# A change to a kernel

A Trainium2 kernel in raw Bass. Each change is traced through the code before it is run; then its result is given, and at the end why.

## The inputs

From the reference program:

~~~python
kernel_name = 'mk_conv_preact_d2_conv_nchw192_cf5e6d'
~~~

The reference program's inputs, by name, type and shape:

~~~text
x: float32 [16, 192, 56, 56]
L0_conv_Wk: float32 [192, 192]
L0_conv_Wv: float32 [192, 192]
L0_conv_Wr: float32 [192, 192]
L0_conv_Wo: float32 [192, 192]
L0_conv_ln_g: float32 [192]
L0_conv_ln_b: float32 [192]
L0_conv_w_decay: float32 [192]
L0_conv_u: float32 [192]
L1_conv_g1: float32 [192]
L1_conv_b1: float32 [192]
L1_conv_g2: float32 [192]
L1_conv_b2: float32 [192]
L1_conv_W_in_x: float32 [384, 192]
L1_conv_W_in_z: float32 [384, 192]
L1_conv_conv_w_f: float32 [384, 4]
L1_conv_conv_b_f: float32 [384]
L1_conv_W_xproj_f: float32 [44, 384]
L1_conv_W_dt_f: float32 [384, 12]
L1_conv_dt_bias_f: float32 [384]
L1_conv_A_log_f: float32 [384, 16]
L1_conv_D_f: float32 [384]
L1_conv_conv_w_b: float32 [384, 4]
L1_conv_conv_b_b: float32 [384]
L1_conv_W_xproj_b: float32 [44, 384]
L1_conv_W_dt_b: float32 [384, 12]
L1_conv_dt_bias_b: float32 [384]
L1_conv_A_log_b: float32 [384, 16]
L1_conv_D_b: float32 [384]
L1_conv_W_out: float32 [192, 384]
L1_conv_b_out: float32 [192]
~~~

## The kernel

This version passes the check below. Parts that the changes do not touch are left out, as marked.

~~~python
from contextlib import ExitStack
import concourse.bass as bass
from concourse import mybir
F32 = mybir.dt.float32
ALU = mybir.AluOpType
ACT = mybir.ActivationFunctionType
B, C, L = 16, 192, 3136
CP, CJ = 96, 2
T, NC = 448, 7
EJ = 3
NS = 16
R = 12
CLAMP = 30.0
NI = 2 * NC
NP = NS // 2
PER = EJ * NP
Q = NI * PER
# ... lines 18 to 30 stand in the diff
        self.e, self.at = e, {}
    def wait_ge(self, sem, value):
        if value > self.at.get(sem.num, 0):
            self.e.wait_ge(sem, value)
            self.at[sem.num] = value
def ch(c):
    return slice(c * T, (c + 1) * T)
def rev(ap, s):
    return ap[:, ::-1] if s else ap
def side_schedule():
    pe, act, dve, pool, sp = [], [], [], [], []
    def conv(i, e, t):
        if (i, e) == (0, 0):
            dve.append((t, "cd", i, e))
        else:
            pe.append((t, "cv", i, e))
        act.extend([(t + 1.9, "c1", i, e), (t + 2.6, "c2", i, e), (t + 3.2, "c3", i, e), (t + 3.9, "c4", i, e)])
        dve.append((t + 4.6, "xc", i, e))
    def step_size(i, e, t):
        pe.append((t, "t", i, e))
        act.extend([(t + 1, "t1", i, e), (t + 2, "t2", i, e), (t + 2.6, "t3", i, e)])
# ... lines 52 to 67 stand in the diff
        act.extend([(t + 2, "z1", i, e), (t + 2.7, "z2", i, e), (t + 3.3, "z3", i, e), (t + 4, "z4", i, e)])
# ... lines 69 to 75 stand in the diff
            pe += [(t - 0.2, "n1", i, 0), (t + 2.1, "n2", i, 0)]
            act += [(t + 1.9, "nq", i, 0), (t + 3.0, "nr", i, 0), (t + 4.6, "xh", i, 0)]
            if i:
                pool += [(t + 3.4, "nm", i, 0)]
            else:
                dve += [(t + 1.9, "nq", i, 0), (t + 3.4, "nm", i, 0)]
            sp += [(t + 5, "nw", i, 0), (t + 8, "xw", i, 0)]
            for e, (u, v) in enumerate(((4.2, 6.4), (4.3, 7.4), (6.2, 11))):
                pe.append((t + u, "x", i, e))
                act.append((t + u + 1.2, "xe", i, e))
                conv(i, e, t + v)
            project(i, t + 15.6, (1.2, 1.7, 4.7), 1.2)
        else:
            sp += [(t - 8, "xl", i, 0), (t + 9, "nl", i, 0)]
# ... lines 90 to 95 stand in the diff
            for k in range(CJ):
                o = t + 2 * PER + (4, 6)[k]
                pe.append((o, "o", i, k))
                dve.append((o + 1.5, "ou", i, k))
            sp.append((o + 2.5, "out", i, 0))
            sp.append((t + PER + 4, "yl", i, 0))
        for e in range(EJ):
            t = NP * (EJ * i + e + 1) + LAG - 1
            if not s:
                act.append((t + 0.9, "ye", i, e))
            else:
                dve.append((t + 1.5, "ye", i, e))
        if not s:
            sp.append((t + 1.5, "ys", i, 0))
    sp += [(PER * (NC - 2) + 13, "dg", 1, 0), (PER * (NI - 2) + 13, "dg", 0, 0)]
    dve += [(PER * (i + 2) + 12 if i < NI - 2 else Q + 5, "st", CHUNK[i][1], 0) for i in range(NC, NI - 1)]
    plans = [sorted(p, key=lambda a: a[0]) for p in (pe, act, dve, pool, sp)]
    jobs, used = {}, {}
    for k, (t, name, i, e) in enumerate(a for a in plans[0] if a[1] != "dp"):
        banks = WBANK if t >= -10 else [*WBANK, 0, 1, 2, 3]
        b = banks[k % len(banks)]
        jobs[name, i, e] = (k, b, used.get(b, 0))
        used[b] = used.get(b, 0) + 1
        if t < -10:
            first = dict(used)
    jobs["cv", 0, 0] = (None, DUBANK, 0)
    return plans, jobs, first
class Steps:
# ... lines 124 to 132 left out
def build(nc, d, ctx):
    def sb(name, shape, dt=F32):
        return ctx.enter_context(nc.sbuf_tensor(name, shape, dt))
    def sem(name):
        return ctx.enter_context(nc.semaphore(name))
    ident = sb("ident", [128, 128])
# ... lines 139 to 154 left out
    Am = [sb(f"A{s}", [128, 2 * EJ, NP]) for s in range(2)]
# ... lines 156 to 158 left out
    zero = sb("zero", [128, EJ, 3])
# ... lines 160 to 167 left out
    arena = sb("arena", [128, arena_n])
    ps = ctx.enter_context(nc.psum_tensor("ps", [128, 8, 512], F32))
    s_ld = [sem(f"x_loaded{c}") for c in range(NC)]
    cd = nc.dram_tensor("bc_rows", (2, 2 * NS, T), F32, kind="Internal").ap()
# ... lines 172 to 177 stand in the diff
    loads = [
        (ident, d["c_ident"]), (grp, d["c_grp"]), (rep, d["c_rep"]), (ones, d["c_ones"]),
        (w0[:, :, 0:C], d["wk"]), (w0[:, :, C:2 * C], d["wv"]), (w0[:, :, 2 * C:3 * C], d["wr"]),
        (wo[0], d["wo0"]), (wo[1], d["wo1"]), (lnv, d["lnv"]), (wuv[:, :, 0:2], d["wuv"]), (bout, d["b_out"]),
# ... lines 182 to 184 left out
        loads += [(xpw[s], d[f"xpw{s}"]), (wdt[s], d[f"wdt{s}"]), (Am[s], d[f"alog{s}"]),
                  (vece[s][:, 0:3, :], d[f"vece{s}"]), (tap[:, s, :], d[f"tap{s}"])]
    s_w = sem("weights_loaded")
    s_we = sem("weights_exp")
# ... lines 189 to 194 stand in the diff
        def _(e):
            for dst, src in loads:
                e.dma_start(dst[:], src).then_inc(s_w, 16)
            for c in range(NC):
# ... lines 199 to 208 stand in the diff
            e.activation(wuv[:, :, 2], wuv[:, :, 0], ACT.Exp).then_inc(s_we, 1)
            for s in range(2):
                e.activation(Am[s][:, :, :], Am[s][:, :, :], ACT.Exp).then_inc(s_we, 1)
            e.wait_ge(s_wv, 3)
            e.activation(wuv[:, :, 3], wuv[:, :, 3], ACT.Exp).then_inc(s_we, 1)
        @blk.vector
        def _(e):
# ... lines 216 to 233 left out
            e.memset(eps[:, :], 1e-5)
            e.memset(half[:, :], -0.6931471805599453)
            for s in range(2):
                e.tensor_scalar(Am[s][:, :, :], Am[s][:, :, :], -1.0, None, ALU.mult, ALU.bypass)
# ... lines 238 to 243 stand in the diff
                    e.wait_ge(s_wd, 32)
                for j in range(EJ):
                    for k in range(4):
                        m = e.tensor_scalar(diag[:, j, k, :], ident[:, :], tap[:, s, 4 * j + k:4 * j + k + 1], None,
# ... lines 248 to 254 left out
        def _(e):
# ... lines 256 to 266 left out
    class Norm:
        def __init__(self, ph, banks):
            self.v, self.t, self.a = sem(ph + "_stat_vec"), sem(ph + "_stat_sum"), sem(ph + "_stat_exp")
# ... lines 270 to 287 left out
        def scalar(self, e, w, base):
# ... lines 289 to 291 left out
            e.activation(gs[:, 4, :], gs[:, 3, :], ACT.Exp, scale=-0.5).then_inc(self.a, 1)
    at = [0]
    def take(*shape, parts=128, phase=None):
        if phase is not None:
            at[0] += (phase - at[0]) % 4
        n = 1
        for s in shape:
            n *= s
        o = at[0]
        at[0] += n
        assert at[0] <= arena_n, at[0]
        v = arena[0:parts, o:o + n]
        if len(shape) == 2:
            v = v.rearrange("p (a b) -> p a b", a=shape[0])
        elif len(shape) == 3:
            v = v.rearrange("p (a b c) -> p a b c", a=shape[0], b=shape[1])
        return v
# ... lines 309 to 331 left out
    b_ag, b_in, b_ws, b_bm, b_bi = (sem("b_" + k) for k in ("aggr", "init", "scaled", "bias_sum", "bias"))
    b_k, b_v, b_kv, b_o, b_ed, b_s2, b_s1, b_eb, b_ea = (sem("b_" + k) for k in
                                                         ("k", "v", "kcopy", "max", "edge", "db", "da", "eb", "ea"))
    b_bv, b_sc, b_dn, b_ca, b_ln, b_iv, b_tn, b_nw, b_y = (sem("b_" + k) for k in
                                                           ("bv", "scan", "dennum", "carry", "ln", "inv", "newt",
                                                            "newton", "y"))
    b_r, b_r1, b_r2, b_r3, b_rg = (sem("b_" + k) for k in ("recept", "rrelu", "rexp", "rln", "gate"))
    b_ha, b_h, b_mn, b_hc, b_sq, b_vr, b_rl, b_rs, b_hn, b_op, b_xo = (
        sem("b_" + k) for k in ("hadd", "h", "mean", "cent", "sq", "var", "rln2", "rsq", "hn", "out", "x"))
    b_hx, b_hv = sem("b_hadd_v"), sem("b_h_v")
    b_xb, b_t, b_xa = sem("b_x_biased"), sem("b_out_scaled"), sem("b_x_added")
    s_sw = [sem(f"y_swapped{s}") for s in range(MID + 1)]
# ... lines 344 to 415 left out
    def layer0_vector(e):
        w = Waits(e)
        for k in range(3):
            e.memset(Ot[:, 2 * k, 0:1], -1e38).then_inc(b_in, 1)
            e.memset(bq[:, k, 0:T1 + 1:T1], 0.0).then_inc(b_in, 1)
# ... lines 421 to 435 left out
        def side(g):
            for name, n, k in steps.due(g):
# ... lines 438 to 450 left out
                if name == "hc":
                    w.wait_ge(b_mn, n + 1)
                    e.tensor_tensor(ha, ha, o, ALU.subtract).then_inc(b_hc, 1)
                    e.tensor_tensor(hm, hm, rev(o[late_rows, :], f), ALU.subtract).then_inc(b_hc, 1)
                if name == "hn":
                    w.wait_ge(b_rs, n + 1)
                    e.tensor_tensor(ha, ha, o, ALU.mult).then_inc(b_hn, 1)
                    e.tensor_tensor(hm, hm, rev(o[late_rows, :], f), ALU.mult).then_inc(b_hn, 1)
# ... lines 459 to 471 left out
        for U in range(ROUNDS):
# ... lines 473 to 491 left out
            if 0 <= u < NU:
# ... lines 493 to 495 left out
                e.scalar_tensor_tensor(bq[:, u % 3, T1 + 1:2 * T1], ps[:, VB, 0:T], bi[:, u % 3 // 2:u % 3 // 2 + 1],
                                       bq[:, u % 3, 1:T1], ALU.add, ALU.mult).then_inc(b_bv, 1)
# ... lines 498 to 514 left out
        for _ in range(n):
            e.matmul(ps[:, b, 0:3 * 128], ident[:, :], skipd[:, 0, :, :].rearrange("p a b -> p (a b)"), start=True, stop=True)
    def layer0_tensor(e):
        w = Waits(e)
        n0.tensor(e, w, 2)
        def product(b, m, s, t):
            f, r = x1[:, :, ch(s)], x1[:, :, ch(NC - 1 - s)]
            o = C * m
            for i in range(CJ):
                last = dict(start=i == 0, stop=i == 1)
                if t == 0:
                    k = e.matmul(ps[:, b, 0:T], ws[:, i, o:o + 128], f[:, i, :], **last)
                if t == 1:
                    k = e.matmul(ps[:, b, 0:T], ws[:, i, o:o + 128], rev(r[:, i, :], 1), **last)
                if t == 2:
                    e.matmul(ps[0:64, b, 0:T], ws[:, i, o + 128:o + C], f[:, i, :], **last)
                    k = e.matmul(ps[64:128, b, 0:T], ws[:, i, o + 128:o + C], rev(r[:, i, :], 1), **last)
            return k
        def keys(u):
            w.wait_ge(b_kv, u)
            product(KB, 0, *divmod(u, 3)).then_inc(b_k, 1)
        steps = Steps(plan0_pe)
        def side(g):
            for name, n, k in steps.due(g):
                if name == "r":
# ... lines 540 to 542 left out
                    product(JB[n % 2], 2, s, t).then_inc(b_r, 1)
                    continue
                two = (n, n + 1) if n else (n,)
# ... lines 546 to 610 left out
        for U in range(ROUNDS):
# ... lines 612 to 614 left out
            if U < NU:
                w.wait_ge(b_bv, U)
                product(VB, 1, *divmod(U, 3)).then_inc(b_v, 1)
# ... lines 618 to 620 left out
    def layer0_scalar(e):
# ... lines 622 to 624 left out
        def copy(u):
            w.wait_ge(b_k, u + 1)
            w.wait_ge(b_s2, u - 1)
            e.activation(kk[:, u % 2, :], ps[:, KB, 0:T], ACT.Copy).then_inc(b_kv, 1)
        steps = Steps(plan0_act)
        def side(g):
            for name, n, k in steps.due(g):
                o = ps[:, JB[n % 2], 0:T] if name in ("r1", "r2") else stat(n)
                if name == "r1":
# ... lines 634 to 636 left out
                    e.activation(o, o, ACT.Exp, scale=-1.0, bias=CLAMP).then_inc(b_r2, 1)
                if name == "r2":
# ... lines 639 to 641 left out
                    e.activation(sg[:, n, :], o, ACT.Exp, scale=-1.0, bias=half[:, :]).then_inc(b_rg, 1)
# ... lines 643 to 654 left out
                if name == "rs":
# ... lines 656 to 658 left out
                    e.activation(rd[:, n - 3, :] if n > 2 else o, o, ACT.Exp, scale=-0.5).then_inc(b_rs, 1)
        copy(0)
        for U in range(ROUNDS):
# ... lines 662 to 664 left out
            if 0 <= u < NU:
# ... lines 666 to 669 left out
                e.activation(rc[:, u % 2, :], rc[:, u % 2, :], ACT.Exp, scale=-1.0).then_inc(b_iv, 1)
            side(U - 0.5)
            if U < NU:
                s, t = divmod(U, 3)
                if U + 3 < NU:
                    w.wait_ge(b_o, U + 1)
                    w.wait_ge(b_s1, U - 2)
                    e.activation(Ot[:, 2 * t + 1 - s % 2, 0:1], Ot[:, 2 * t + s % 2, T:T1], ACT.Copy).then_inc(b_ed, 1)
                w.wait_ge(b_s2, U + 1)
                b = bq[:, t, 1:T1]
                e.activation(b, b, ACT.Exp).then_inc(b_eb, 1)
# ... lines 681 to 685 left out
            if 0 <= u < NU - 3:
                w.wait_ge(b_sc, u + 1)
                e.activation(bq[:, u % 3, 0:T1 + 1:T1], atile(u)[:, T:2 * T1:T1], ACT.Copy).then_inc(b_ca, 1)
# ... lines 689 to 740 left out
    nrm = take(2, CJ * T, parts=CP)
    xh = [take(EJ, T + 3) for _ in range(2)]
    xc = take(NXC, T, phase=0)
    dt = take(NDT, T, phase=2)
# ... lines 745 to 752 stand in the diff
    pr = take(NPR, 2 * T)
    yf = take(EJ, T)
    gy = take(EJ, T)
    gz = take(EJ, T, phase=2)
    zs = take(T, phase=0)
    car = take(2 * EJ, NP)
    tmp = gz[0:CP, :, :]
    plans, jobs, first = side_schedule()
    plan_pe, plan_act, plan_dve, plan_pool, plan_sp = plans
    n1 = Norm("c", (5, 6))
    c_ex, c_rs, c_bv, c_bp, c_sc, c_ca, c_mc, c_sm, c_ya, c_yv = (
        sem("c_" + k) for k in ("decay", "reset", "bprod_v", "bprod_p", "scan", "carry", "mulc", "sum", "yfwd", "ybwd"))
    c_wt, c_cd = sem("c_job"), sem("c_conv_v")
    c_wf = [sem(f"c_free{b}") for b in range(8)]
    c_ns, c_nc, c_nq, c_nr, c_nm = (sem("c_" + k) for k in ("nsc", "ncen", "nsq", "nrs", "nrm"))
    c_pad, c_xh, c_c1, c_c2, c_c3, c_c4 = (sem("c_" + k) for k in ("pad", "halo", "crel", "cexp", "cln", "csig"))
    c_t1, c_t2, c_t3, c_du, c_dp = (sem("c_" + k) for k in ("tabs", "texp", "tln", "du", "dups"))
    c_z1, c_z2, c_z3, c_z4, c_g = (sem("c_" + k) for k in ("zrel", "zexp", "zln", "zsig", "gate"))
# ... lines 771 to 781 stand in the diff
            return
        w.wait_ge(c_wt, jobs[name, i, e][0] + 1)
    def bank_of(name, i, e=0):
        return jobs[name, i, e][1]
    def freed(w, name, i, e=0):
        _, b, k = jobs[name, i, e]
        w.wait_ge(c_wf[b], k + 1)
    def pair(q):
        r, p = divmod(q, NP)
        i, e = divmod(r, EJ)
        return r, i, e, p, CHUNK[i][0]
    def two(ap):
# ... lines 794 to 810 stand in the diff
    def layer1_tensor(e):
        w = Waits(e)
        n1.tensor(e, w, 0)
        busy(e, 2, DUBANK)
        steps = Steps(plan_pe)
        behind = {("n1", 0): (2, DUBANK), ("n2", 0): (3, DUBANK), ("cv", 2): (3, YBANK), ("xp", 0): (1, YBANK)}
        def job(name, i, k):
            _, b, n = jobs[name, i, k]
            w.wait_ge(c_wf[b], n)
            return ps[:, b, 0:T]
        def side(g):
            for name, i, k in steps.due(g):
                s, c = CHUNK[i]
                if name == "dp":
                    r = EJ * i + k
                    freed(w, "cv", 0, 0)
                    w.wait_ge(c_du, r + 1)
                    w.wait_ge(c_bv, NV[NP * r])
# ... lines 829 to 834 stand in the diff
                    for j in range(CJ):
                        m = e.matmul(o[0:CP, :], ones[0:CP, 0:CP], nrm[:, i % 2, j * T:j * T + T], start=j == 0, stop=j == 1)
                    m.then_inc(c_wt, 1)
                if name == "n2":
# ... lines 839 to 842 left out
                    m.then_inc(c_wt, 1)
                if name == "x":
# ... lines 845 to 849 left out
                    m.then_inc(c_wt, 1)
                if name == "cv":
                    if s:
                        w.wait_ge(s_xl[i % 2], 32 * ((i - NC) // 2 + 1))
                        w.wait_ge(s_dg, 16)
# ... lines 855 to 862 left out
                    m.then_inc(c_wt, 1)
                if name == "xp":
# ... lines 865 to 869 left out
                    m.then_inc(c_wt, 1)
                if name == "t":
                    freed(w, "xp", i)
                    o = job(name, i, k)
                    e.matmul(o, wdt[s][:, k * 128:(k + 1) * 128], res[0:R + 1, :], start=True, stop=True).then_inc(c_wt, 1)
                if name == "z":
                    w.wait_ge(s_nl[i % 2], 16 * ((i - NC) // 2 + 1))
# ... lines 877 to 880 left out
                    m.then_inc(c_wt, 1)
                if name == "o":
                    o = job(name, i, k)
                    for j in range(EJ):
                        w.wait_ge(c_yv, EJ * (i - NC) + j + 1)
                        m = e.matmul(o[0:CP, :], wout[:, j, k * CP:(k + 1) * CP], gy[:, j, :],
                                     start=j == 0, stop=j == EJ - 1)
# ... lines 888 to 895 stand in the diff
                y = ps[:, YBANK, 0:T]
                if p == 0:
                    y_free(w, r)
                    freed(w, "cv", i, k)
                    e.matmul(y, skipd[:, s, k, :], xc[:, r % NXC, :], start=True, stop=False)
                if s and p == NP - 1:
                    w.wait_ge(s_yl[i % 2], 16 * ((i - NC) // 2 + 1))
                    e.matmul(y, ident[:, :], yf[:, k, :], start=False, stop=False)
                if p % 2:
                    w.wait_ge(c_mc, q + 1)
                    for a in range(2):
                        for h in range(2):
                            m = e.matmul(ps[64 * h:64 * h + 64, YBANK, 0:T], rep[:, 0:64],
                                         pr[:, (q - 1 + h) % NPR, a * T:a * T + T], start=False,
                                         stop=p == NP - 1 and a == 1)
# ... lines 911 to 913 left out
        side(Q + 200)
    def layer1_vector(e):
        w = Waits(e)
        w.wait_ge(n1.v, n1.vector(e, w, 0))
        e.tensor_scalar(nrm[:, 0, T:2 * T], x1[:, 1, ch(0)], gs[:, 4, 1:2], gs[:, 5, 1:2], ALU.mult,
# ... lines 919 to 925 stand in the diff
                if name == "st":
                    w.wait_ge(s_ld[i], 16)
                    for j in range(CJ):
# ... lines 929 to 932 left out
                if name == "nc":
                    filled(w, "n1", i)
                    b = bank_of("n1", i)
# ... lines 936 to 938 left out
                    e.tensor_tensor(o, o, ps[0:CP, b, 0:T], ALU.subtract).then_inc(c_wf[b], 1)
                if name == "nq":
                    freed(w, "n1", i)
# ... lines 942 to 958 left out
                if name == "xc":
# ... lines 960 to 962 left out
                    e.scalar_tensor_tensor(o, ps[:, b, 0:T], vece[s][:, 0, k:k + 1], o, ALU.add,
                                           ALU.mult).then_inc(c_wf[b], 1)
                if name == "td":
# ... lines 966 to 968 left out
                    e.scalar_tensor_tensor(o, ps[:, b, 0:T], 0.0, o, ALU.max, ALU.add).then_inc(c_wf[b], 1)
                if name == "ye":
                    n = EJ * (i - NC) + k
                    w.wait_ge(c_sm, NP * (r + 1))
                    w.wait_ge(c_g, n + 1)
# ... lines 974 to 976 left out
                if name == "ou":
                    filled(w, "o", i, k)
                    b = bank_of("o", i, k)
                    x = x1[:, k, ch(c)]
                    e.scalar_tensor_tensor(x, ps[0:CP, b, 0:T], bout[:, k:k + 1], x, ALU.add,
                                           ALU.add).then_inc(c_wf[b], 1)
        def product(q):
            r, i, k, p, s = pair(q)
            w.wait_ge(c_dp, r + 1)
            b_loaded(w, i, p)
            w.wait_ge(c_sc, q - NB + 1)
            e.tensor_tensor(two(bb[:, q % NB, :]), ps[:, DUBANK, 0:T].unsqueeze(1).to_broadcast([128, 2, T]),
                            br[:, p - 1:p + 1, :], ALU.mult).then_inc(c_bv, 1)
        def scan(q):
            r, i, k, p, s = pair(q)
            w.wait_ge(c_ex, 2 * q + 2)
            product_done(w, q)
            w.wait_ge(c_rs, q + 1)
# ... lines 995 to 1007 stand in the diff
    def layer1_scalar(e):
        e.preload_act_table_set("natural_log_exp_and_others")
        w = Waits(e)
        n1.scalar(e, w, 0)
        steps = Steps(plan_act)
        def side(g):
            for name, i, k in steps.due(g):
                s, c = CHUNK[i]
                r = EJ * i + k
                if name == "ns":
                    w.wait_ge(n1.v, 5)
                    if i > 1:
                        filled(w, "x", i - 2, EJ - 1)
                        w.wait_ge(s_nw, 16 * (i - 1))
# ... lines 1022 to 1030 left out
                if name == "nr":
# ... lines 1032 to 1034 left out
                    e.activation(rs, ps[0:CP, b, 0:T], ACT.Ln, bias=eps[0:CP, :]).then_inc(c_wf[b], 1)
                    freed(w, "n2", i)
                    e.activation(rs, rs, ACT.Exp, scale=-0.5).then_inc(c_nr, 1)
                if name == "xh" and i:
# ... lines 1039 to 1041 left out
                    e.activation(xh[i % 2][:, :, 0:3], xh[(i - 1) % 2][:, :, T:T + 3], ACT.Copy).then_inc(c_xh, 1)
                if name == "xe":
                    filled(w, "x", i, k)
                    b = bank_of("x", i, k)
                    if i > 1:
                        filled(w, "cv", i - 2, EJ - 1)
                        w.wait_ge(s_xw, 16 * (i - 1))
                    e.activation(xh[i % 2][:, k, 3:T + 3], ps[:, b, 0:T], ACT.Identity,
                                 bias=bxz[:, 0, k:k + 1]).then_inc(c_wf[b], 1)
                if name == "c1":
                    filled(w, "cv", i, k)
                    if r >= NXC:
                        w.wait_ge(c_sm, NP * (r - NXC) + 1)
                        w.wait_ge(c_du, r - NXC + 1)
                    e.activation(xc[:, r % NXC, :], ps[:, bank_of("cv", i, k), 0:T], ACT.Relu,
                                 bias=vece[s][:, 3, k:k + 1]).then_inc(c_c1, 1)
                if name == "c2":
                    o = xc[:, r % NXC, :]
                    w.wait_ge(c_c1, r + 1)
                    e.activation(o, o, ACT.Exp, scale=-1.0, bias=CLAMP).then_inc(c_c2, 1)
                if name == "c3":
                    o = xc[:, r % NXC, :]
                    w.wait_ge(c_c2, r + 1)
                    e.activation(o, o, ACT.Ln, bias=1.0).then_inc(c_c3, 1)
                if name == "c4":
                    o = xc[:, r % NXC, :]
                    w.wait_ge(c_c3, r + 1)
                    e.activation(o, o, ACT.Exp, scale=-1.0).then_inc(c_c4, 1)
                if name == "p1":
                    filled(w, "xp", i)
# ... lines 1072 to 1077 stand in the diff
                    filled(w, "t", i, k)
                    o = ps[:, bank_of("t", i, k), 0:T]
                    spread(w, s_dt, 4, r - NDT)
                    w.wait_ge(c_du, r - NDT + 1)
                    e.activation(dt[:, r % NDT, :], o, ACT.Abs).then_inc(c_t1, 1)
                if name == "t2":
                    o = dt[:, r % NDT, :]
                    w.wait_ge(c_t1, r + 1)
                    e.activation(o, o, ACT.Exp, scale=-1.0).then_inc(c_t2, 1)
                if name == "t3":
# ... lines 1088 to 1093 stand in the diff
                    e.activation(gy[:, k, :], ps[:, YBANK, 0:T], ACT.Copy).then_inc(c_ya, 1)
                if name == "z1":
                    filled(w, "z", i, k)
                    o = ps[:, bank_of("z", i, k), 0:T]
# ... lines 1098 to 1101 left out
                    e.activation(o, o, ACT.Relu, bias=bxz[:, 2, k:k + 1]).then_inc(c_z1, 1)
                if name == "z2":
                    n = EJ * (i - NC) + k
                    o = ps[:, bank_of("z", i, k), 0:T]
                    w.wait_ge(c_z1, n + 1)
                    e.activation(o, o, ACT.Exp, scale=-1.0, bias=CLAMP).then_inc(c_z2, 1)
                if name == "z3":
                    n = EJ * (i - NC) + k
                    o = ps[:, bank_of("z", i, k), 0:T]
                    w.wait_ge(c_z2, n + 1)
                    e.activation(o, o, ACT.Ln, bias=1.0).then_inc(c_z3, 1)
                if name == "z4":
                    n = EJ * (i - NC) + k
                    b = bank_of("z", i, k)
                    w.wait_ge(c_z3, n + 1)
                    w.wait_ge(c_g, n)
                    e.activation(zs[:, :], ps[:, b, 0:T], ACT.Exp, scale=-1.0).then_inc(c_wf[b], 1)
        def decay(q):
            r, i, k, p, s = pair(q)
            spread(w, s_dt, 4, r)
# ... lines 1122 to 1139 stand in the diff
            w.wait_ge(c_sc, q + 1)
            h = hh[:, q % NH, :]
            n = p - p % 2
            e.activation(car[:, 2 * k + p % 2, n:n + 2], h[:, 0:T1 + 1:T1] if s else h[:, T - 1:W2:T1],
                         ACT.Copy).then_inc(c_ca, 1)
        side(-10)
        for g in range(-1, Q + 1):
            if g + 1 < Q:
# ... lines 1148 to 1152 left out
        side(Q + 200)
    def layer1_pool(e):
# ... lines 1155 to 1158 left out
        def side(g):
            for name, i, k in steps.due(g):
                r = EJ * i + k
                if name == "nm":
                    w.wait_ge(c_nr, i + 1)
                    freed(w, "n1", i)
                    for j in range(CJ):
                        o = nrm[:, i % 2, j * T:j * T + T]
                        e.tensor_tensor(o, o, tmp[:, 2, :], ALU.mult).then_inc(c_nm, 1)
                if name == "du":
                    freed(w, "t", i, k)
# ... lines 1170 to 1175 stand in the diff
                    freed(w, "z", i, k)
                    e.tensor_tensor(gz[:, k, :], gz[:, k, :], zs[:, :], ALU.mult).then_inc(c_g, 1)
        def product(q):
            r, i, k, p, s = pair(q)
            spread(w, s_du, 2, r)
            b_loaded(w, i, p)
            w.wait_ge(c_sc, q - NB + 1)
            e.tensor_tensor(two(bb[:, q % NB, :]), du2[:, r % NR2, :].unsqueeze(1).to_broadcast([128, 2, T]),
                            br[:, p:p + 2, :], ALU.mult).then_inc(c_bp, 1)
        def output(q):
            r, i, k, p, s = pair(q)
            w.wait_ge(c_sc, q + 1)
            w.wait_ge(s_cl[p // 2], 32 * (i + 1))
            w.wait_ge(c_sm, q - NPR + 1)
            e.tensor_tensor(pr[:, q % NPR, :].rearrange("p (a b) -> p a b", a=2), two(hh[:, q % NH, :]),
                            cr[:, p - p % 2:p - p % 2 + 2, :], ALU.mult).then_inc(c_mc, 1)
        side(-10)
# ... lines 1193 to 1199 stand in the diff
    def layer1_sync(e, xnext, xout):
        w = Waits(e)
        for name, i, k in Steps(plan_sp).due(Q + 200):
            if name == "dg":
                filled(w, "cv", NC - 1 if i else NI - 1, EJ - 1)
                e.dma_start(diag[:, :, :, :], dd[i]).then_inc(s_dg, 16)
                continue
            s, c = CHUNK[i]
            if name == "nw":
                w.wait_ge(c_nm, 2 * i + 2)
                e.dma_start(nd[c], nrm[:, i % 2, :].rearrange("p (j t) -> p j t", j=CJ)).then_inc(s_nw, 16)
            if name == "nl":
                w.wait_ge(s_nw, 16 * NC)
                if i - 2 >= NC:
                    filled(w, "z", i - 2, EJ - 1)
                else:
                    filled(w, "x", i - 2, EJ - 1)
                e.dma_start(nrm[:, i % 2, :].rearrange("p (j t) -> p j t", j=CJ), nd[c]).then_inc(s_nl[i % 2], 16)
            if name == "xw":
                for j in range(EJ):
                    freed(w, "x", i, j)
                e.dma_start(xd[c], xh[i % 2][:, :, 3:T + 3]).then_inc(s_xw, 16)
            if name == "xl":
                w.wait_ge(s_xw, 16 * NC)
                filled(w, "cv", i - 2, EJ - 1)
                if i - 1 < NC:
                    w.wait_ge(c_xh, NC - 1)
                e.dma_start(xh[i % 2][:, :, 0:T], xd[c]).then_inc(s_xl[i % 2], 16)
                e.dma_start(xh[i % 2][:, :, T:T + 3], xd[c + 1][:, :, 0:3]).then_inc(s_xl[i % 2], 16)
# ... lines 1229 to 1237 stand in the diff
                    for q in (PER * i - NP + 2 * k, PER * i - NP + 2 * k + 1):
# ... lines 1239 to 1251 stand in the diff
                freed(w, "t", i, k)
                w.wait_ge(c_ex, 2 * NP * (r - NR2 + 1))
                for h in range(2):
                    for j in range(2):
                        e.dma_start(dt2[64 * j:64 * j + 64, r % NR2, h, :],
                                    dt[64 * h:64 * h + 64, r % NDT, :]).then_inc(s_dt[r % NR2], 16)
# ... lines 1258 to 1264 stand in the diff
            if name == "ys":
                w.wait_ge(c_ya, EJ * (i + 1))
                e.dma_start(yd[i], gy[:, :, :]).then_inc(s_yw, 16)
            if name == "yl":
                w.wait_ge(s_yw, 16 * NC)
                if i > NC:
                    w.wait_ge(c_sm, PER * i)
                e.dma_start(yf[:, :, :], yd[c]).then_inc(s_yl[i % 2], 16)
            if name == "out":
                freed(w, "o", i, 0)
                freed(w, "o", i, 1)
                e.dma_start(xout[:, :, ch(c)], x1[:, :, ch(c)]).then_inc(s_out, 16)
                w.wait_ge(s_out, 16 * (i - NC + 1))
                e.dma_start(x1[:, :, ch(c)], xnext[:, :, ch(c)]).then_inc(s_ld[c], 16)
        w.wait_ge(s_out, 16 * NC)
        w.wait_ge(s_dg, 32)
    with nc.Fori(0, B) as b:
        xnext, xout = x_of(d["x"][1:B + 1], b), x_of(d["out"], b)
        with nc.Block() as blk:
            @blk.gpsimd
            def _(e):
# ... lines 1286 to 1292 left out
        with nc.Block() as blk:
            @blk.sync
            def _(e):
# ... lines 1296 to 1300 left out
    with nc.Block() as blk:
        @blk.sync
        def _(e):
            for k in s_ld:
                e.wait_ge(k, 16)
def kernel(**inputs):
# ... lines 1307 to 1310 left out
    l0, l1 = "L0_conv_", "L1_conv_"
# ... lines 1312 to 1319 left out
    arrays = {
# ... lines 1321 to 1330 left out
        "b_out": np.ascontiguousarray(v[l1 + "b_out"].reshape(CJ, CP).T),
        "wx": wt(v[l1 + "W_in_x"], CP), "wz": wt(v[l1 + "W_in_z"], CP),
        "vec1": cols([l1 + "g1", l1 + "b1", l1 + "g2", l1 + "b2"], CP),
        "wout": wt(v[l1 + "W_out"], 128),
    }
    for s, sfx in enumerate("fb"):
        w = wt(v[l1 + "W_xproj_" + sfx], 128)
        xp = np.zeros((128, EJ, 64), np.float32)
        xp[:, :, 0:R] = w[:, :, 0:R]
        xp[:, :, 32:64] = w[:, :, R:]
# ... lines 1341 to 1347 stand in the diff
    nc = bacc.Bacc("TRN2", target_bir_lowering=False, num_devices=1)
    d = {k: nc.dram_tensor("in_" + k, a.shape, mybir.dt.from_np(a.dtype), kind="ExternalInput").ap()
         for k, a in arrays.items()}
    d["out"] = nc.dram_tensor("out_0", (B, C, L), F32, kind="ExternalOutput").ap()
    program(nc, d)
    r = run_bass_kernel_spmd(nc, [{"in_" + k: a for k, a in arrays.items()}], core_ids=[0])
    return r.results[0]["out_0"].reshape(B, C, 56, 56)
~~~

## The check

Each version is built for the chip and then run in the instruction-level simulator with its race detector on. The run must end, and the outputs must be finite and agree with the reference within bounds. A version can fail by a data race, a semaphore race, a deadlock, NaN or inf, wrong values, a read of memory that it has not written, or a refusal by the build. The simulator fills memory that was never written with NaN and refuses most reads of bytes that still belong to an earlier tile.

## Change 1, to the kernel above

~~~diff
--- before.py
+++ after.py
@@ -18,13 +18,20 @@
 CHUNK = [(0, c) for c in range(NC)] + [(1, c) for c in reversed(range(NC))]
 T1 = T + 1
 W2 = 2 * T + 1
-ON_VECTOR = [[0, 1, 0, 1, 0, 1, 0, 1]] * 3
-NV = [0]
+POOL, DVE, PE = range(3)
+MAKER = [[POOL, DVE, POOL, DVE, POOL, DVE, PE, PE]] * 3
+def maker(q):
+    return MAKER[q // NP % EJ][q % NP]
+NG, NV, NE = [0], [0], [0]
 for _q in range(Q):
-    NV.append(NV[-1] + ON_VECTOR[_q // NP % EJ][_q % NP])
+    for _n, _k in ((NG, POOL), (NV, DVE), (NE, PE)):
+        _n.append(_n[-1] + (maker(_q) == _k))
+TB, NTB = 112, 4
+RS = 511
 AHEAD, LAG = 2, 2
 NB, NH, NPR = 3, 3, 4
 NXC, NDT, NDU, NR2 = 5, 3, 3, 3
+NDR = 3
 DECAY, DUBANK, YBANK, WBANK = (0, 2), 4, 5, (6, 7)
 class Waits:
     def __init__(self, e):
@@ -52,16 +59,21 @@
         dve.append((t + 2.9, "td", i, e))
         pool.append((t + 3.9, "du", i, e))
         pe.append((max(NP * (EJ * i + e) - 2, t + 4.5), "dp", i, e))
-        sp.extend([(t + 3.4, "dd", i, e), (t + 5, "ud", i, e)])
+        pe.append((t + 5.2, "dT", i, e))
+        act.append((t + 6, "dS", i, e))
+        sp.extend([(max(t + 3.4, NP * (EJ * i + e - 2) - 0.5 if i else t), "dd", i, e), (t + 5, "ud", i, e)])
     def project(i, t, u, v):
         pe.append((t, "xp", i, 0))
         act.append((t + v, "p1", i, 0))
         sp.append((t + 1.5, "cw", i, 0))
+        sp.append((t + 1.6, "zw", i, 0))
+        sp.append((max(t + 6.2, PER * i - 0.3), "zl", i, 0))
         for e in range(EJ):
             step_size(i, e, t + u[e] if i or not e else (-1.9, 1)[e - 1])
         for G in range(4):
             r = PER * i - NP + 2 * G if i else -100
-            sp.append((max(r + 1, t + 2 + 4 * (G > 0 and not i)), "bl", i, G))
+            if G < 3:
+                sp.append((max(r + 1, t + 2 + 4 * (G > 0 and not i)), "bl", i, G))
             sp.append((max(r + 3, t + 2.1 + 4 * (not i)), "cl", i, G))
     def gate(i, e, t):
         pe.append((t, "z", i, e))
@@ -69,7 +81,7 @@
         pool.append((t + 4.8, "g", i, e))
     for i in range(NI):
         s = CHUNK[i][0]
-        t = PER * (i - 1) if i else -60
+        t = PER * (i - 1) - 2.5 * (i > 1) if i else -60
         if not s:
             act += [(t - 1.7, "ns", i, 0)]
             dve += [(t + 1.0, "nc", i, 0)]
@@ -90,6 +102,7 @@
             for e, v in enumerate((1.3, 8.7, 10.7)):
                 conv(i, e, t + v)
             project(i, t + 15.6, (1.9, 2.3, 5), 1.5)
+            t += 2.5
             gate(i, 0, t + 21.6)
             gate(i, 1, t + 24)
             gate(i, 2, t + 31)
@@ -172,6 +185,9 @@
     nd = nc.dram_tensor("x_normed", (NC, CP, CJ, T), F32, kind="Internal").ap()
     xd = nc.dram_tensor("x_projected", (NC + 1, 128, EJ, T), F32, kind="Internal").ap()
     dd = nc.dram_tensor("taps", (2, 128, EJ, 4, 128), F32, kind="Internal").ap()
+    zd = nc.dram_tensor("b_diagonals", (T * T1,), F32, kind="Internal").ap()
+    zblocks = zd.rearrange("(k m) -> k m", k=NTB)[:, 0:TB * T].rearrange("k (p c) -> p k c", c=T)
+    zrows = zd.rearrange("(t x) -> t x", x=T1)[:, 0:T:TB].rearrange("t n -> n t")
     yd = nc.dram_tensor("y_forward", (NC, 128, EJ, T), F32, kind="Internal").ap()
     def x_of(x, b):
         return x[bass.ds(b, 1)].rearrange("o (j p) n -> p (o j) n", p=CP)
@@ -189,6 +205,7 @@
     s_wv = sem("weights_vec")
     s_wb = sem("weights_bias")
     s_wz, s_wg, s_wd = sem("zero_set"), sem("taps_built"), sem("taps_stored")
+    s_wq = sem("diagonals_cleared")
     all_w = 16 * len(loads)
     with nc.Block() as blk:
         @blk.sync
@@ -199,10 +216,13 @@
                 e.dma_start(x1[:, :, ch(c)], x_of(d["x"], 0)[:, :, ch(c)]).then_inc(s_ld[c], 16)
             e.wait_ge(s_wz, 1)
             e.dma_start(xd[NC][:, :, 0:3], zero[:, :, :]).then_inc(s_wd, 16)
+            e.dma_start(zblocks,
+                        arena[0:TB, 0:NTB * T].rearrange("p (k c) -> p k c", k=NTB)).then_inc(s_wq, 16)
             for k, s in enumerate((1, 0)):
                 e.wait_ge(s_wg, k + 1)
                 e.dma_start(dd[s], diag[:, :, :, :]).then_inc(s_wd, 16)
                 e.wait_ge(s_wd, 16 * (k + 2))
+            e.wait_ge(s_wq, 16)
         @blk.scalar
         def _(e):
             e.wait_ge(s_w, all_w)
@@ -238,6 +258,7 @@
                 e.tensor_scalar(vece[s][:, 3, :], vece[s][:, 0, :], CLAMP, None, ALU.add, ALU.bypass)
                 for j in range(EJ):
                     e.tensor_scalar(skipd[:, s, j, :], ident[:, :], vece[s][:, 2, j:j + 1], None, ALU.mult, ALU.bypass)
+            e.memset(arena[0:TB, 0:NTB * T], 0.0)
             e.memset(zero[:, :, :], 0.0).then_inc(s_wz, 1)
             for s in (1, 0):
                 if not s:
@@ -745,8 +766,10 @@
     du = take(NDU, T, phase=0)
     dt2 = take(NR2, 2, T)
     du2 = take(NR2, T, phase=0)
+    duT = take(NDR, NTB, 128, parts=TB)
+    bz = take(NTB, 4 * TB, parts=TB)
     res = take(T)
-    br = take(NP, T, phase=2)
+    br = take(NP - 2, T, phase=2)
     cr = take(NP, T, phase=2)
     bb = take(NB, 2 * T1)
     hh = take(NH, 2 * T1 + 2, phase=0)[:, :, 0:2 * T1]
@@ -771,11 +794,13 @@
     s_nw, s_xw, s_yw, s_cw, s_dg, s_out = (sem(k) for k in ("n_stored", "xp_stored", "y_stored", "bc_stored",
                                                             "taps_loaded", "x_stored"))
     s_xl, s_nl, s_yl = ([sem(f"{k}{b}") for b in range(2)] for k in ("xp_loaded", "n_loaded", "y_loaded"))
+    c_be, c_rz = sem("c_bprod_e"), sem("c_zero")
+    s_zw, s_zl = sem("b_scattered"), sem("b_diag_loaded")
     s_dt, s_du = ([sem(f"{k}{b}") for b in range(NR2)] for k in ("dt_spread", "du_spread"))
     s_bl, s_cl = ([sem(f"{k}{G}") for G in range(4)] for k in ("b_loaded", "c_loaded"))
     sems1 = [n1.v, n1.t, n1.a, c_ex, c_rs, c_bv, c_bp, c_sc, c_ca, c_mc, c_sm, c_ya, c_yv, c_wt, c_cd, *c_wf, c_ns, c_nc,
              c_nq, c_nr, c_nm, c_pad, c_xh, c_c1, c_c2, c_c3, c_c4, c_t1, c_t2, c_t3, c_du,
-             c_dp, c_z1, c_z2, c_z3, c_z4, c_g, s_nw, s_xw, s_yw, s_cw, s_dg, s_out, *s_xl, *s_nl, *s_yl, *s_dt, *s_du, *s_bl, *s_cl]
+             c_dp, c_z1, c_z2, c_z3, c_z4, c_g, s_nw, s_xw, s_yw, s_cw, s_dg, s_out, *s_xl, *s_nl, *s_yl, *s_dt, *s_du, c_be, c_rz, s_zw, s_zl, *s_bl, *s_cl]
     def filled(w, name, i, e=0):
         if (name, i, e) == ("cv", 0, 0):
             w.wait_ge(c_cd, 4)
@@ -794,17 +819,19 @@
         return ap.rearrange("p (a b) -> p a b", a=2)[:, :, 0:T]
     def decays(q):
         b = DECAY[q % 2]
-        return ps[:, b:b + 2, :].rearrange("p a b -> p (a b)")[:, 0:2 * T1]
+        return ps[:, b:b + 2, :].rearrange("p a b -> p (a b)")[:, RS - T:RS + T1 + 1]
     def b_loaded(w, i, p):
         w.wait_ge(s_bl[p // 2], 32 * (i + 1))
     def spread(w, sems, parts, r):
         if r >= 0:
             w.wait_ge(sems[r % NR2], 16 * parts * (r // NR2 + 1))
     def product_done(w, q):
-        if ON_VECTOR[q // NP % EJ][q % NP]:
+        if maker(q) == DVE:
             w.wait_ge(c_bv, NV[q + 1])
+        elif maker(q) == POOL:
+            w.wait_ge(c_bp, NG[q + 1])
         else:
-            w.wait_ge(c_bp, q + 1 - NV[q + 1])
+            w.wait_ge(c_be, NE[q + 1])
     def y_free(w, r):
         w.wait_ge(c_ya, min(r, EJ * NC))
         w.wait_ge(c_yv, r - EJ * NC)
@@ -829,6 +856,14 @@
                     e.matmul(ps[:, DUBANK, 0:T], rep[64:128, :], du[64:128, r % NDU, :], start=True,
                              stop=True).then_inc(c_dp, 1)
                     continue
+                if name == "dT":
+                    r = EJ * i + k
+                    w.wait_ge(c_du, r + 1)
+                    _, b, n = jobs[name, i, k]
+                    w.wait_ge(c_wf[b], n)
+                    for n in range(NTB):
+                        m = e.transpose(ps[0:TB, b, 128 * n:128 * n + 128], du[:, r % NDU, TB * n:TB * n + TB], ident[:, :])
+                    m.then_inc(c_wt, 1)
                 if name == "n1":
                     w.wait_ge(c_ns, 2 * i + 2)
                     o = job(name, i, k)
@@ -888,8 +923,29 @@
                     m.then_inc(c_wt, 1)
                 if not i:
                     busy(e, *behind.get((name, k), (0, 0)))
+        def product(q):
+            r, i, k, p, s = pair(q)
+            b, h = DECAY[q % 2], p % 2
+            w.wait_ge(s_zl, 16 * (i + 1))
+            freed(w, "dT", i, k)
+            w.wait_ge(c_sc, q - 1)
+            n = p - h + 1 - s
+            if i % NC:
+                w.wait_ge(c_ca, q - PER + 1)
+            e.matmul(ps[:, b, RS:RS + 1], ident[:, :], car[:, 2 * k + h, n:n + 1] if i % NC else zero[:, 0, 0:1],
+                     start=True, stop=True)
+            for a in range(2):
+                for n in range(NTB):
+                    for j in range(2):
+                        o = (RS - T) * (1 - a) + TB * n
+                        m = e.matmul(ps[64 * j:64 * j + 64, b + a, o:o + TB],
+                                     duT[:, r % NDR, n, 64 * h:64 * h + 64],
+                                     bz[:, n, (2 * j + a) * TB:(2 * j + a + 1) * TB], start=True, stop=True)
+            m.then_inc(c_be, 1)
         side(-10)
         for g in range(-2, Q + LAG):
+            if 0 <= g + 1 < Q and maker(g + 1) == PE:
+                product(g + 1)
             q = g - LAG
             if 0 <= q < Q:
                 r, i, k, p, s = pair(q)
@@ -919,7 +975,7 @@
                         ALU.add).then_inc(c_ns, 1)
         e.memset(xh[0][:, :, 0:3], 0.0).then_inc(c_pad, 1)
         for b in DECAY:
-            e.memset(ps[:, b, T:T1], 0.0)
+            e.memset(ps[:, b, RS:RS + 1], 0.0)
         steps = Steps(plan_dve)
         def side(g):
             for name, i, k in steps.due(g):
@@ -995,13 +1051,18 @@
             w.wait_ge(c_mc, q - NH + 1)
             w.wait_ge(c_ca, q - NH + 1)
             n = p - p % 2 + s
-            e.tensor_tensor_scan(rev(hh[:, q % NH, 0:W2], s), rev(decays(q)[:, 0:W2], s), rev(bb[:, q % NB, 0:W2], s),
+            f, b = decays(q)[:, 0:W2], bb[:, q % NB, 0:W2]
+            if maker(q) == PE:
+                f, b = b, f
+            if maker(q - 2) == PE and maker(q) != PE and q > 1:
+                w.wait_ge(c_rz, NE[q + 1])
+            e.tensor_tensor_scan(rev(hh[:, q % NH, 0:W2], s), rev(f, s), rev(b, s),
                                  car[:, 2 * k + p % 2, n:n + 1] if i % NC else 0.0, ALU.mult, ALU.add).then_inc(c_sc, 1)
         side(-10)
         for g in range(-AHEAD, Q):
             if g >= 0:
                 scan(g)
-            if g + AHEAD < Q and ON_VECTOR[(g + AHEAD) // NP % EJ][(g + AHEAD) % NP]:
+            if g + AHEAD < Q and maker(g + AHEAD) == DVE:
                 product(g + AHEAD)
             side(g)
         side(Q + 200)
@@ -1072,6 +1133,7 @@
                     b = bank_of("xp", i)
                     if i:
                         w.wait_ge(s_cw, 16 * i)
+                        w.wait_ge(s_zw, 16 * i)
                         filled(w, "t", i - 1, EJ - 1)
                     e.activation(res[0:64, :], ps[0:64, b, 0:T], ACT.Identity, bias=ident[0:64, R:R + 1]).then_inc(c_wf[b], 1)
                 if name == "t1":
@@ -1088,6 +1150,12 @@
                     o = dt[:, r % NDT, :]
                     w.wait_ge(c_t2, r + 1)
                     e.activation(o, o, ACT.Ln, bias=1.0).then_inc(c_t3, 1)
+                if name == "dS":
+                    filled(w, "dT", i, k)
+                    b = bank_of("dT", i, k)
+                    w.wait_ge(c_be, NE[NP * max(r - NDR + 1, 0)])
+                    e.activation(duT[:, r % NDR, :, :].rearrange("p a b -> p (a b)"), ps[0:TB, b, :],
+                                 ACT.Copy).then_inc(c_wf[b], 1)
                 if name == "ye":
                     w.wait_ge(c_sm, NP * (r + 1))
                     w.wait_ge(s_yw, 16 * i)
@@ -1122,18 +1190,26 @@
             if q < 2:
                 for b in range(4):
                     w.wait_ge(c_wf[b], first.get(b, 0))
-            w.wait_ge(c_sc, q - 1)
+            if maker(q) == PE:
+                w.wait_ge(c_sc, q - NB + 1)
+                o = two(bb[:, q % NB, :])
+            else:
+                w.wait_ge(c_sc, q - 1)
+                o = two(decays(q))
+                if q > 1 and maker(q - 2) == PE:
+                    e.activation(ps[:, DECAY[q % 2], RS:RS + 1], zero[:, 0, 0:1], ACT.Copy).then_inc(c_rz, 1)
             for a in range(2):
                 n = p - p % 2 + a
-                e.activation(two(decays(q))[:, a, :], dt2[:, r % NR2, p % 2, :], ACT.Exp,
+                e.activation(o[:, a, :], dt2[:, r % NR2, p % 2, :], ACT.Exp,
                              scale=Am[s][:, 2 * k + p % 2, n:n + 1]).then_inc(c_ex, 1)
         def reset(q):
             r, i, k, p, s = pair(q)
             n = p - p % 2 + 1 - s
             w.wait_ge(c_sc, q - NB + 1)
-            if i % NC:
+            given = i % NC and maker(q) != PE
+            if given:
                 w.wait_ge(c_ca, q - PER + 1)
-            e.activation(bb[:, q % NB, T:T1], car[:, 2 * k + p % 2, n:n + 1] if i % NC else zero[:, 0, 0:1],
+            e.activation(bb[:, q % NB, T:T1], car[:, 2 * k + p % 2, n:n + 1] if given else zero[:, 0, 0:1],
                          ACT.Copy).then_inc(c_rs, 1)
         def carry(q):
             r, i, k, p, s = pair(q)
@@ -1170,6 +1246,8 @@
                     freed(w, "cv", i, k)
                     w.wait_ge(c_dp, r - NDU + 1)
                     spread(w, s_du, 2, r - NDU)
+                    if r >= NDU:
+                        filled(w, "dT", *divmod(r - NDU, EJ))
                     e.tensor_tensor(du[:, r % NDU, :], dt[:, r % NDT, :], xc[:, r % NXC, :],
                                     ALU.mult).then_inc(c_du, 1)
                 if name == "g":
@@ -1193,7 +1271,7 @@
         for g in range(-AHEAD, Q + 1):
             if g >= 1:
                 output(g - 1)
-            if g + AHEAD < Q and not ON_VECTOR[(g + AHEAD) // NP % EJ][(g + AHEAD) % NP]:
+            if g + AHEAD < Q and maker(g + AHEAD) == POOL:
                 product(g + AHEAD)
             side(g)
         side(Q + 200)
@@ -1229,9 +1307,18 @@
             if name == "cw":
                 freed(w, "xp", i)
                 for G in range(4 if i >= 2 else 0):
-                    w.wait_ge(s_bl[G], 32 * (i - 1))
+                    if G < 3:
+                        w.wait_ge(s_bl[G], 32 * (i - 1))
                     w.wait_ge(s_cl[G], 32 * (i - 1))
                 e.dma_start(cd[i % 2], res[32:64, :]).then_inc(s_cw, 16)
+            if name == "zw":
+                w.wait_ge(s_zl, 16 * i)
+                with nc.allow_non_contiguous_dma(reason="one value per row of a block"):
+                    e.dma_start(zrows, res[44:48, :]).then_inc(s_zw, 16)
+            if name == "zl":
+                w.wait_ge(s_zw, 16 * (i + 1))
+                w.wait_ge(c_be, NE[PER * i])
+                e.dma_start(bz[:, :, :], zblocks).then_inc(s_zl, 16)
             if name == "bl":
                 w.wait_ge(s_cw, 16 * (i + 1))
                 if i:
@@ -1239,13 +1326,13 @@
                         product_done(w, q)
                 for j in range(2):
                     e.dma_start(br[64 * j:64 * j + 64, 2 * k:2 * k + 2, :],
-                                cd[i % 2, 4 * k + j:4 * k + 4:2, :].unsqueeze(0).to_broadcast([64, 2, T])).then_inc(s_bl[k], 16)
+                                cd[i % 2, 4 * k + 2 * j:4 * k + 2 * j + 2, :].unsqueeze(0).to_broadcast([64, 2, T])).then_inc(s_bl[k], 16)
             if name == "cl":
                 w.wait_ge(s_cw, 16 * (i + 1))
                 w.wait_ge(c_mc, PER * i - NP + 2 * k + 2)
                 for j in range(2):
                     e.dma_start(cr[64 * j:64 * j + 64, 2 * k:2 * k + 2, :],
-                                cd[i % 2, NS + 4 * k + j:NS + 4 * k + 4:2, :].unsqueeze(0).to_broadcast(
+                                cd[i % 2, NS + 4 * k + 2 * j:NS + 4 * k + 2 * j + 2, :].unsqueeze(0).to_broadcast(
                                     [64, 2, T])).then_inc(s_cl[k], 16)
             if name == "dd":
                 r = EJ * i + k
@@ -1258,7 +1345,7 @@
             if name == "ud":
                 r = EJ * i + k
                 w.wait_ge(c_du, r + 1)
-                w.wait_ge(c_bp, NP * (r - NR2 + 1) - NV[NP * max(r - NR2 + 1, 0)])
+                w.wait_ge(c_bp, NG[NP * max(r - NR2 + 1, 0)])
                 for j in range(2):
                     e.dma_start(du2[64 * j:64 * j + 64, r % NR2, :],
                                 du[0:64, r % NDU, :]).then_inc(s_du[r % NR2], 16)
@@ -1341,7 +1428,7 @@
         arrays[f"xpw{s}"] = xp
         arrays[f"wdt{s}"] = np.concatenate([v[l1 + "W_dt_" + sfx].T, v[l1 + "dt_bias_" + sfx].reshape(1, -1)])
         arrays[f"alog{s}"] = np.ascontiguousarray(
-            v[l1 + "A_log_" + sfx].reshape(2 * EJ, 64, NP, 2).transpose(3, 1, 0, 2).reshape(128, 2 * EJ, NP))
+            v[l1 + "A_log_" + sfx].reshape(2 * EJ, 64, 4, 2, 2).transpose(3, 1, 0, 2, 4).reshape(128, 2 * EJ, NP))
         arrays[f"vece{s}"] = cols([l1 + "conv_b_" + sfx, l1 + "dt_bias_" + sfx, l1 + "D_" + sfx], 128)
         arrays[f"tap{s}"] = np.ascontiguousarray(
             v[l1 + "conv_w_" + sfx].reshape(EJ, 128, 4).transpose(1, 0, 2).reshape(128, EJ * 4))
~~~

### Trace

1. Hunks in order.
- Constants: `MAKER` gives pairs p=0,2,4 to Pool, 1,3,5 to Vector, 6,7 to PE. `NG/NV/NE` count them. `RS = 511`, `TB, NTB = 112, 4`, `NDR = 3`.
- Schedule: PE job `dT` at t+5.2, ACT job `dS` at t+6, SP jobs `zw` and `zl`, a later `dd`, no `bl` for G=3. Chunks i>1 move 2.5 earlier.
- DRAM `zd`, its clear from `arena` (`s_wq`), and the arena memset.
- Arena: `duT`, `bz` added; `br` shrinks to 6 rows. Sems `c_be, c_rz, s_zw, s_zl`.
- `decays` moves to flat columns 63..960. `product_done` becomes three-way.
- PE: `dT` transposes and `product`. Vector: operand swap in the scan, `c_rz` wait. ACT: `dS`, decay into `bb`, RS zeroing, `reset`. Pool: `du` waits on `dT`.
- SP: `zw`, `zl`, new `bl`/`cl` row order. Host: `alog` permutation.

2. State order. `br` index 2k+a on half j now holds row 4k+2j+a. `reshape(2*EJ, 64, 4, 2, 2).transpose(3, 1, 0, 2, 4)` puts state 4G+2j+a at index 2G+a on half j. `cr` follows the same rule. The three agree.

3. Diagonals. `zrows` writes element 449t+112n. With t=112k+p that is 50288k+448p+(112n+p), which `zblocks` reads as `bz[p, k, 112n+p]`. The largest offset inside a block is 111·449+336=50175, below 112·448=50176. Rows `res[44:48]` are B states 12..15, row 2j+a, matching `(2 * j + a) * TB`. The off-diagonal zeros come from the clear; `s_wz` is attached to the later memset on the same FIFO Vector queue, and sync ends with `e.wait_ge(s_wq, 16)`.

4. Decay layout. The slice [63:961] has 898 = 2·T1 columns. a=0 occupies bank b columns 63..510, the reset is column 511, and a=1 starts at column 0 of bank b+1. PE writes at `(RS - T) * (1 - a) + TB * n`, so each matmul stays in one bank. Every one has `start=True` and overwrites, so no accumulation depends on the written bits. The swapped scan takes one PSUM input, which is legal for the Vector engine.

5. Could a preamble `dT`, writing all 512 columns, spoil the zero at column 511 of bank 0 or 2? PE jobs before -10 are n1, n2, x, x, x, cv1, cv2, xp, t(0,0), dT(0,0), so dT has k=9. `banks[9 % 6]` in [6,7,0,1,2,3] is bank 1, which holds no reset column. `first` counts it, so `decay(0)` and `decay(1)` wait for its release.

6. `c_rz`: at q=8, `NE[9]`=2, while `decay(8)` supplies only the first increment. Does the scan block? The second comes from `decay(9)`, which needs `c_sc` ≥ 8, that is scan(7). It does not need scan(8), so the count is late but reachable provided the ACT loop issues `decay(g+1)` first in its iteration; the interior of that loop is partly left out.

7. Buffer reuse. `zl` waits for `c_be` at `NE[PER * i]`, and `dS` waits for `NE[NP * max(r - NDR + 1, 0)]`; `du` waits for `dT` of r-3. `zw` waits for the previous `zl`, and `p1` waits for `s_zw`. These close overwriting of `bz`, `duT`, `du`, `zd` and `res`. The arena total cannot be compared with its limit, since `arena_n` is left out.

8. Work banks. From t ≥ -10 jobs alternate between banks 6 and 7 by k, and `dp` is not counted. A job waits for the consumer of the job two places ahead of it in its bank. Does the new `dT` order fit the ACT order?
Regular forward chunk, i≥2, offsets from its t: t 16.8, 17.3, 20.3; dT 22.0, 22.5; next n1 23.8. dT(e0) reuses the bank of t(e1), released by `td` at 20.2. dT(e1) reuses the bank of t(e2); its `td` needs t3(e2) at 22.9, which on ACT follows dS(e0) at 22.8, and dT(e0) is already issued by then. No cycle arises.

9. Now i=1, where the shift is irregular: `t = PER * (i - 1) - 2.5 * (i > 1)` gives 0 for i=1 but 21.5 for i=2. So `n1` of chunk 2 is at 21.3. PE order becomes t(1,2) at 15.6+4.7=20.3, n1(2) at 21.3, dT(1,0) at 16.8+5.2=22.0, dT(1,1) at 22.5. Chunk 0's last PE job is dT(0,2) at 6.2, and chunk 2's n2 is at 23.6, so nothing else falls between.

10. dT(1,0) is therefore two places after t(1,2) and has its bank. PE stands at `w.wait_ge(c_wf[b], n)` until t(1,2) is released. The release is `td`: `e.scalar_tensor_tensor(o, ps[:, b, 0:T], 0.0, o, ALU.max, ALU.add).then_inc(c_wf[b], 1)`. Its waits are left out, but `o` is the dt tile that t3 finishes with `ACT.Ln`, so the release has to follow t3(1,2).

11. t3(1,2) is an ACT job at 20.3+2.6=22.9. dS(1,0) is at 16.8+6=22.8, so it is ahead in the sorted ACT plan. dS begins with `filled(w, "dT", i, k)`, a wait for dT(1,0). The ring is: PE dT(1,0) waits for td(1,2), td waits for t3(1,2), t3 stands behind dS(1,0) on ACT, and dS waits for dT(1,0). In-order queues offer no way round it.

12. Could another increment of that bank's `c_wf` release PE? Each job has one release and `used` counts t(1,2) among those required; n1(2) sits in the other bank. The ring holds on every schedule.

13. The arithmetic of the PE product, layouts and buffer waits close. The work-bank ring at the passage from chunk 1 to chunk 2 is certain and comes in the first image, before any output is compared. The forecast is a deadlock, with the left-out `td` waits as the remaining uncertainty.

Verdict before the run: it deadlocks (chance of passing: 10 in 100).

### Result

The version deadlocked.

~~~text
DeadlockException: Deadlock detected!
simulate(): machine quiescent with 14 timeline(s) still parked — deadlock:
  Core 0: PE waits for ACT, ACT waits for PE.
  The program has branches, so an instruction said to be still to come may never run.
  Core 0: PE is stuck at I-10806 (Matmult, kernel.py:865): c_free7 (Sem188) is 9 and must be >= 10. ACT I-4560 (Activation, kernel.py:1096) adds 1 on each pass of its loop, and ACT is stuck in that loop at I-4819; 100 more instructions would add to it.
  Core 0: ACT is stuck at I-4819 (EventSemaphore, just before kernel.py:1157): c_job (Sem179) is 27 and must be >= 28. PE I-10523 (Matmult, kernel.py:871) adds 1 on each pass of its loop, and PE is stuck in that loop at I-10806; 208 more instructions would add to it.
  Core 0: DVE is stuck at I-8029 (TensorScalarPtr, kernel.py:1025): c_tln (Sem202) is 5 and must be >= 6. ACT I-4600 (Activation, kernel.py:1152) adds 1 on each pass of its loop, and ACT is stuck in that loop at I-4819; 41 more instructions would add to it.
  Core 0: PL is stuck at I-3160 (Even
~~~

## Trying a fix

Step 11 found this ring: PE at c_free7 is dT(1,0), ACT at c_job 28 is dS(1,0), DVE at c_tln 6 is td(1,2). dS must follow t3(1,2). Backward chunks repeat the slip: dT(e2) takes z0's bank, but dS(26.6) precedes z4(28.1); dT must precede z0.

~~~diff
--- before.py
+++ after.py
@@ -60,6 +60,6 @@
         pool.append((t + 3.9, "du", i, e))
         pe.append((max(NP * (EJ * i + e) - 2, t + 4.5), "dp", i, e))
-        pe.append((t + 5.2, "dT", i, e))
-        act.append((t + 6, "dS", i, e))
+        pe.append((t + (3.4 if i >= NC and e == EJ - 1 else 5.2), "dT", i, e))
+        act.append((t + 6.4, "dS", i, e))
         sp.extend([(max(t + 3.4, NP * (EJ * i + e - 2) - 0.5 if i else t), "dd", i, e), (t + 5, "ud", i, e)])
     def project(i, t, u, v):
~~~

dS(1,0) moves to 23.2, behind t3(1,2) at 22.9. In backward chunks dT(e2) moves from 25.8 to 24.0, ahead of z0 at 24.1, so the next cv waits for dS and z1 for z0's z4. Backward chunks were never reached: c4 and c1 of neighbouring convolutions tie in time there, and SP order and numbers stay untested. Chance of passing: 52 in 100.

The patched version deadlocked.

~~~text
DeadlockException: Deadlock detected!
simulate(): machine quiescent with 42 timeline(s) still parked — deadlock:
  core 0 I-12382: parked on DeviceAcquire { device: Engine { engine: PE, component: WAIT_STAGE }, role: OTHER, parts: DeviceParts { mask: 65535, mode: 0 } }
  core 0 I-12382: parked on SemWait { wait: SyncWait { sync_type: semaphore, id: 188, ant_name: Some("c_free7"), wait_mode: sem_ge_imm, wait_value: Some(56), wait_reg: None }, receive_overhead_ns: 29 }
  core 0 I-12383: parked on DeviceAcquire { device: Engine { engine: PE, component: WAIT_STAGE }, role: OTHER, parts: DeviceParts { mask: 65535, mode: 0 } }
  core 0 I-12384: parked on DeviceAcquire { device: Engine { engine: PE, component: WAIT_STAGE }, role: OTHER, parts: DeviceParts { mask: 65535, mode: 0 } }
[cut]
~~~

### A second try, on top of the first

The first fault is gone: c_free7 now stands at 56, far past 10; the hazard named as a tie shows. The message is cut after PE's wait. Bank 7 takes jobs 1, 7, 11, 13 and so on, so a job waiting for 56 is k = 11 + 2·54 = 119. Chunks 0 to 6 hold 104 jobs; counting on gives cv(8,1) 117, z(7,2) 118, cv(8,2) 119. So cv(8,2), at 176.2, waits for xc(8,1) at 178.8. DVE has ye(7,0) before it, at 178.5, needing c_sm 176, whose sum PE issues at g=177. Likely the left-out `due` releases cv(8,2) at 176, ahead of that sum. The 2.5 shift set this off, moving cv1 before z2. A repair must take z2 from between the two convolutions.

~~~diff
--- before.py
+++ after.py
@@ -106,5 +106,5 @@
             gate(i, 0, t + 21.6)
             gate(i, 1, t + 24)
-            gate(i, 2, t + 31)
+            gate(i, 2, t + 34.5)
             for k in range(CJ):
                 o = t + 2 * PER + (4, 6)[k]
~~~

z2 moves behind cv(8,2), which then follows z1 or, in later chunks, the second output job in its bank; both are released before its c1. z2 itself follows cv(8,1), released at 34.8 on the same scale, after the sum that ye needs is issued. z4 ends at 38.5, before the next t at 39. Left-out waits, the later backward chunks and all values remain untested, so a further fault is quite possible. Chance of passing: 57 in 100.

The patched version passed the check.

The run confirms that moving `dS`, the last backward `dT` and z2 lets the check finish with correct values; it was not run on a chip. It cures both faults and keeps the change, but the gate of z2 starts 3.5 plan steps later and the bank rotation stays blind to release times. The reading of `due` was a guess. "Backward chunks repeat" fails for chunk 13, and each "must" in the tries is too strong, since other moves in the plan could break those rings too. In the second try `c_free7` does not stand at 56: 56 is the count that PE waits for, and the semaphore is still below it. The tie of c4 and c1 takes no part in the ring which that try goes on to name.

## Why change 1 failed

The rule comes from `banks[k % len(banks)]`: from plan time -10 on, work banks 6 and 7 alternate whatever their release times. A job's bank must therefore be released by work that stands, on every in-order queue, ahead of the job itself and of whatever waits for it.

Before the change no `dT` stood in the rotation. The job two places after t(1,2) was n2 of chunk 2 at 26.1, when t(1,2), due for release at 23.2, was planned to be free.

The second fault breaks the same rule through DVE and PE. Before the change z2 at 31 came ahead of the next cv1 at 32.7, so cv2 took the bank of z2. The shift put cv1 first. That this closes a ring rests on left-out lines, but moving z2 alone after that run let the check pass.

A chip would hang on the first ring too: the Trainium skill ("PSUM — Partial Sum Buffer") gives ScalarE and VectorE strict FIFO queues and matmuls in program order.

The trace in hindsight. The forecast was right. Steps 9 to 11 decided it. Step 9 is false in "Chunk 0's last PE job is dT(0,2) at 6.2": dp(0,2) is planned at max(14, 5.5) = 14. Its "so nothing else falls between" is false too: dp(1,0), planned at max(22, 21.3) = 22 and appended ahead of dT(1,0), comes between n1(2) and dT(1,0). Neither dp takes a work bank, so the ring stands. Step 1's "Chunks i>1 move 2.5 earlier" is too broad: in backward chunks `t += 2.5` leaves the gates and output jobs at their old times, and so cv1 passed z2. Step 10 inferred td's wait from left-out lines, and DVE standing at `c_tln` 5 of 6 settles it. Step 6's doubt about `c_rz` did not stop the patched version, which passed with that wait unchanged. Step 8 worked through regular forward chunks; backward chunks were not traced, and the first try's run stopped there on a second fault.

To carry over. When a change adds jobs to a fixed rotation of PSUM banks, or shifts jobs within it, number the jobs by plan time and check that neither each bank's previous consumer nor anything it waits for sits, on an in-order queue, behind the new job or behind an instruction that waits for it. Check the irregular first chunks and the backward chunks separately.
